# A change to a kernel

A Trainium2 kernel in raw Bass. Each change is traced through the code before it is run; then its result is given, and at the end why.

## The inputs

From the reference program:

~~~python
kernel_name = 'mk_gnn_resnorm_d2_gnn_r8_1ce8ad'
~~~

The reference program's inputs, by name, type and shape:

~~~text
x: float32 [6250, 128]
src: int32 [100000]
dst: int32 [100000]
edge_attr_64: float32 [100000, 64]
edge_weight: float32 [100000]
L0_gnn_We1: float32 [64, 128]
L0_gnn_be1: float32 [128]
L0_gnn_We2: float32 [128, 128]
L0_gnn_be2: float32 [128]
L0_gnn_Wt: float32 [1, 128]
L0_gnn_bt: float32 [128]
L0_gnn_Wn1: float32 [256, 128]
L0_gnn_bn1: float32 [128]
L0_gnn_Wn2: float32 [128, 128]
L0_gnn_bn2: float32 [128]
L1_gnn_W_rel0: float32 [128, 128]
L1_gnn_b_rel0: float32 [128]
L1_gnn_W_root0: float32 [128, 128]
L1_gnn_W_rel1: float32 [128, 128]
L1_gnn_b_rel1: float32 [128]
L1_gnn_W_root1: float32 [128, 128]
~~~

## The kernel

This version passes the check below. Parts that the changes do not touch are left out, as marked.

~~~python
import concourse.bass as bass
from concourse import mybir
from contextlib import ExitStack
def gnn_program(nc, x, src, dst, edge_attr, edge_time, We1, be1, We2, be2, Wt, bt, Wn1, bn1, Wn2, bn2,
                Wr0, br0, Wo0, Wr1, br1, Wo1, out):
    f32, bf16, i32 = mybir.dt.float32, mybir.dt.bfloat16, mybir.dt.int32
    ALU, ACT, AX = mybir.AluOpType, mybir.ActivationFunctionType, mybir.AxisListType
    P = 128
    N, F = x.shape
    E, CH = edge_attr.shape
    NT = -(-N // P)
    NP = NT * P
    WN = P
    NWIN = NP // WN
    TPG = 4
    GE = TPG * P
    NG = -(-E // GE)
    LAST = E - GE
    REPEATED = NG * GE - E
    U = 4
    assert NG % U == 0 and F == P
    HALVES = 2
    CT = 7
    NCH = NT // CT
    CN = CT * P
    BR = 4
    NODE_ROUND = NG // U - 2 - (NCH - 2) * BR
    LAG = 5
    VT = 4
    assert NCH * CT == NT and NCH == 7 and NODE_ROUND > NCH + 2
    TAIL = N - (NT - 1) * P
    EPS = 1e-5
    NOWHERE = float(1 << 20)
    NPH = 3
    table = [nc.dram_tensor(f"table{i}", (NP, F), f32, kind="Internal").ap() for i in range(NPH)]
    ctx = ExitStack()
    with ctx:
        def sb(name, shape, dt=f32):
            return ctx.enter_context(nc.sbuf_tensor(name, shape, dt))
        def bank(name):
            return ctx.enter_context(nc.psum_tensor(name, [P, 512], f32))
        def sem(name):
            return ctx.enter_context(nc.semaphore(name))
        we1, we2 = sb("we1", [CH, P]), sb("we2", [P, P])
        wn1, wn2 = sb("wn1", [P, 2, P]), sb("wn2", [P, P])
        wr = [sb("wr0", [P, P]), sb("wr1", [P, P])]
        wo = [sb("wo0", [P, P]), sb("wo1", [P, P])]
        cols = sb("cols", [P, 4])
        be1_c, be2_c, wt_c, bt_c = (cols[:, i:i + 1] for i in range(4))
        bias_rows = sb("bias_rows", [P, NPH, P])
        bn2_row = sb("bn2_row", [1, P])
        ident = sb("ident", [P, P])
        iota = sb("iota", [P, WN])
        win_base = sb("win_base", [P, NWIN])
        ones = sb("ones", [P, P])
        ones16 = sb("ones16", [P, P], bf16)
        acc_a, acc_b, degree = sb("acc_a", [P, NP]), sb("acc_b", [P, NP]), sb("degree", [P, NP])
        acc = [acc_a, acc_b, acc_a]
        x_rows = acc_b[:, :].rearrange("p (t f) -> p t f", f=F)
        own = sb("own", [P, NT, F])
        GC = HALVES * P * TPG
        dst_abs, dst_rel, src_idx = sb("dst_abs", [P, GC]), sb("dst_rel", [P, GC]), sb("src_idx", [P, GC], i32)
        base_row = sb("base_row", [1, HALVES * P], i32)
        flag = sb("flag", [1, 1], i32)
        prep = own[:, 0:4 * HALVES * TPG, :].rearrange("p t f -> p (t f)").rearrange("p (a h e) -> p a h e", a=4, h=HALVES)
        dst_i, src_i = prep[:, 0].bitcast(i32), prep[:, 1].bitcast(i32)
        dst_g, src_g = prep[:, 2], prep[:, 3]
        lo, hi, base, over = (sb(n, [P, HALVES]) for n in ("lo", "hi", "base", "over"))
        over1, over_f = sb("over1", [P, 1]), sb("over_f", [1, 1])
        past_due = sb("past_due", [P, HALVES, NCH - 1])
        due, late = sb("due", [P, HALVES]), sb("late", [P, HALVES])
        diag = sb("diag", [P, HALVES, P])
        ea = sb("ea", [P, U, TPG, CH])
        tsb = sb("tsb", [P, U, GE])
        eaT, h1, tw, efT = sb("eaT", [CH, 2, GE]), sb("h1", [P, 2, GE]), sb("tw", [P, 2, GE]), sb("efT", [P, 2, GE])
        idx = sb("idx", [P, U, TPG], i32)
        rows = sb("rows", [P, U, TPG, F])
        msg = sb("msg", [P, 2, TPG, F])
        onehot = sb("onehot", [P, 2, TPG, WN])
        rel_w = sb("rel_w", [P, TPG])
        xs, fm = sb("xs", [P, 2, CT, F]), sb("fm", [P, 2, CN])
        nm, done_rows = sb("nm", [P, 2, CT, F]), sb("done_rows", [P, 2, CT, F])
        stats, mv = sb("stats", [P, 2, CT, 6]), sb("mv", [P, 2, CT, 2])
        std, rstd, shift = (sb(n, [P, 2, CT]) for n in ("std", "rstd", "shift"))
        eps_c = sb("eps_c", [P, 1])
        B = [bank(f"bank{i}") for i in range(8)]
        ps_t, ps_h, ps_e, ps_z, ps_s, ps_d = B[:6]
        def pair(i):
            return [B[2 * i], B[2 * i + 1]]
        SPAN = [(0, 4), (4, CT)]
        def width(t):
            return (SPAN[t][1] - SPAN[t][0]) * P
        def in_fm(t):
            return slice(SPAN[t][0] * P, SPAN[t][1] * P)
        def as_rows(bank_ap, t):
            return bank_ap[:, 0:width(t)].rearrange("p (t f) -> p t f", f=F)
        s = {n: sem(n) for n in (
            "weights", "src_in", "dst_in", "src_cast", "src_turned", "src_ready", "dst_turned", "bounds", "edge_pads", "first_weights", "consts", "ident_zero", "zeroed", "prep", "prep_pe", "masked", "lists_ready",
            "idx_ready", "t_done", "a_done", "m1_done", "h_done", "m2_done", "sig_done", "b_done", "m3_done",
            "c_done", "r_done", "oh_done", "seg_done", "acc_done", "gen_rel", "gen_oh", "gen_seg", "gen_acc",
            "link", "passed_SP", "passed_Pool", "passed_PE", "passed_DVE", "acc_a_clear", "own_part", "inverse")}
# ... lines 102 to 110 left out
        def wait(eng, semaphore, value):
            if not isinstance(value, int) or value > 0:
                eng.wait_ge(semaphore, value)
        def wait_alone(eng, semaphore, value):
            wait(eng, semaphore, value)
            if not isinstance(value, int):
                eng.sem_inc(s["passed_" + str(eng.engine).split(".")[-1]], 1)
        def over_chunks(eng, step):
            for c in range(2):
                step(c, c, 0)
            with eng.Fori(1, NCH // 2) as i:
                for u in range(2):
                    step(2 * i + u, u, i)
            step(NCH - 1, (NCH - 1) % 2, (NCH - 1) // 2)
        def over_chunks_unrolled(eng, step):
            for c in range(NCH):
                step(c, c % 2, c // 2)
        def is_chunk(c):
            return not isinstance(c, int) or c < NCH
        def over_steps(eng, step, lags):
            for k in range(2 * U):
                step(k, k % U, k)
            with eng.Fori(2, NG // U) as i:
                for u in range(U):
                    step(i * U + u, u, i)
            for k in range(NG, NG + lags):
                step(k, k % U, k)
        def has(k, lag):
            return not isinstance(k, int) or 0 <= k - lag < NG
        def rows_written(eng, n, c):
            eng.wait_ge(node[n]["rows"], c + 1)
            if n != 1:
                eng.wait_ge(node[n]["rows_v"], c + 1)
        def table_stored(eng, m):
            eng.wait_ge(tables, m + 1)
        def node_blocks(eng, step, first, hook, done):
            def block(c, start, rounds):
                for h in range(2 * U):
                    step((start + h // U) * U + h % U, h % U, start + h // U)
                    hook(c, h)
                if rounds > 2:
                    with eng.Fori(2, rounds) as r:
                        for u in range(U):
                            step((start + r) * U + u, u, start + r)
                done(c)
# ... lines 156 to 159 left out
        def over_steps_and_chunks(eng, step, hook, done, lags):
            for k in range(2 * U):
                step(k, k % U, k)
            with eng.Fori(2, NODE_ROUND) as i:
                for u in range(U):
                    step(i * U + u, u, i)
            node_blocks(eng, step, NODE_ROUND, hook, done)
            for k in range(NG, NG + lags):
                step(k, k % U, k)
        def until_stored(eng, n):
            return lambda c: eng.wait_ge(stored[n + 1][0], 16 * (c + 1))
        block = ctx.enter_context(nc.Block())
        @block.sync
        def _(sp):
            cursor = [0]
            def one(dst_ap, src_ap, semaphore):
                sp.dma_start(dst_ap, src_ap).then_inc(semaphore, 16)
            def load_rows(semaphore, frm, c, u):
                if isinstance(c, int) and c == NCH - 1 and frm.shape[0] < NP:
                    sp.dma_start(xs[:, u, 0:CT - 1, :],
                                 frm[c * CN:c * CN + (CT - 1) * P, :].rearrange("(t p) f -> p t f", p=P)).then_inc(semaphore, 16)
                    sp.dma_start(xs[0:TAIL, u, CT - 1, :], frm[N - TAIL:N, :]).then_inc(semaphore, 16)
                else:
                    sp.dma_start(xs[:, u, :, :],
                                 frm[bass.ds(c * CN, CN), :].rearrange("(t p) f -> p t f", p=P)).then_inc(semaphore, 32)
            def store_rows(m, to, c, u):
                if isinstance(c, int) and c == NCH - 1 and to.shape[0] < NP:
                    sp.dma_start(to[c * CN:c * CN + (CT - 1) * P, :].rearrange("(t p) f -> p t f", p=P),
                                 done_rows[:, u, 0:CT - 1, :]).then_inc(stored[m][u], 16)
                    sp.dma_start(to[N - TAIL:N, :], done_rows[0:TAIL, u, CT - 1, :]).then_inc(stored[m][u], 16)
                else:
                    sp.dma_start(to[bass.ds(c * CN, CN), :].rearrange("(t p) f -> p t f", p=P),
                                 done_rows[:, u, :, :]).then_inc(stored[m][u], 16)
            def load_x(c):
                tiles = CT - (c == NCH - 1)
                sp.dma_start(x_rows[:, c * CT:c * CT + tiles, :],
                             x[c * CN:c * CN + tiles * P, :].rearrange("(t p) f -> p t f", p=P)).then_inc(x_in[c], 16)
            load_x(0)
            one(wn1[:, :, :], Wn1.rearrange("(a k) n -> k a n", a=2), s["first_weights"])
            one(bias_rows[:, 0, :], bn1.rearrange("(a n) -> a n", a=1).to_broadcast((P, P)), s["first_weights"])
            load_x(1)
            sp.wait_ge(s["edge_pads"], 3)
            full = (NG - 1 - P) // 64 * 64
            for to, frm, got in ((src_i, src, "src_in"), (dst_i, dst, "dst_in")):
                one(to[:, 0, :], frm[0:P * GE].rearrange("(q e) -> q e", e=GE), s[got])
                one(to[0:full, 1, :], frm[P * GE:(P + full) * GE].rearrange("(q e) -> q e", e=GE), s[got])
                one(to[full:NG - 1 - P, 1, :], frm[(P + full) * GE:(NG - 1) * GE].rearrange("(q e) -> q e", e=GE), s[got])
                one(to[NG - 1 - P:NG - P, 1, :], frm[LAST:E].rearrange("(q e) -> q e", e=GE), s[got])
                load_x(2 if to is src_i else 3)
            for c in range(4, NCH):
                load_x(c)
            sp.dma_start(x_rows[0:TAIL, NT - 1, :], x[N - TAIL:N, :]).then_inc(x_in[NCH - 1], 16)
            for w, d in ((we1, We1), (we2, We2), (wn2, Wn2), (wr[0], Wr0), (wr[1], Wr1), (wo[0], Wo0), (wo[1], Wo1)):
                one(w[:, :], d, s["weights"])
            for m, v in ((1, br0), (2, br1)):
                one(bias_rows[:, m, :], v.rearrange("(a n) -> a n", a=1).to_broadcast((P, P)), s["weights"])
            one(bn2_row[:, :], bn2.rearrange("(a n) -> a n", a=1), s["weights"])
            for i, v in enumerate((be1, be2, None, bt)):
                one(cols[:, i:i + 1], Wt.rearrange("a n -> n a") if v is None else v.rearrange("(n a) -> n a", a=1), s["weights"])
            def nodes0(c, u, i):
                wait(sp, proj[0]["rows"], c + 1)
                store_rows(0, table[0], c, u)
            over_chunks(sp, nodes0)
            def edges(g, u, i):
                wait(sp, s["t_done"], g - U + 1)
                first = LAST if isinstance(g, int) and g == NG - 1 else g * GE
                sp.dma_start(ea[:, u, :, :], edge_attr[bass.ds(first, GE), :].rearrange("(p j) c -> p j c", j=TPG)).then_inc(ea_in[u], 16)
                wait_alone(sp, s["sig_done"], g - U + 1)
                sp.dma_start(tsb[:, u, :], edge_time[bass.ds(first, GE)].rearrange("(a e) -> a e", a=1).to_broadcast((P, GE))).then_inc(ts_in[u], 16)
            for g in range(U):
                edges(g, g, g)
# ... lines 231 to 233 left out
            def own_loads(m):
                def load_own(c, m=m):
                    wait(sp, proj[m]["rows"], c)
                    load_rows(proj[m]["in0"], table[m], c, 0)
                    if m == 2:
                        load_rows(proj[m]["in1"], table[1], c, 1)
                load_own(0)
                with sp.Fori(1, NCH) as c:
                    load_own(c)
            def store(n, c, u):
                rows_written(sp, n, c)
                store_rows(n + 1, table[n + 1] if n < 2 else out, c, u)
# ... lines 246 to 258 left out
            def sorted_order():
                at = NODE_ROUND + 2
                def rounds(eng_range, start):
                    with sp.Fori(*eng_range) as r:
                        for u in range(U):
                            edges((start + r) * U + u, u, start + r)
# ... lines 265 to 278 left out
                    store(n, NCH - 1, 1)
                    sp.wait_ge(stored[n + 1][0], 16 * (NCH - 1))
                    sp.wait_ge(stored[n + 1][1], 16 * (1 + (n == 2)))
                    sp.sem_inc(tables, 1)
            sp.wait_ge(s["lists_ready"], 1)
            spread = sp.value_load(flag[0:1, 0:1], min_val=0, max_val=1)
            with sp.If(spread == 0):
                sorted_order()
            with sp.Else():
                any_order()
        @block.gpsimd
        def _(pool):
            nc.gpsimd.memset(dst_i[:, 1, :], N).then_inc(s["edge_pads"], 1)
            nc.gpsimd.memset(src_i[:, 1, :], 0).then_inc(s["edge_pads"], 1)
            nc.gpsimd.memset(x_rows[:, NT - 1, :], 0.0).then_inc(s["edge_pads"], 1)
            nc.gpsimd.memset(ident[:, :], 0.0).then_inc(s["ident_zero"], 1)
            pool.wait_ge(s["ident_zero"], 1)
            nc.gpsimd.affine_select(out=ident[:, :], in_=ident[:, :], compare_op=ALU.not_equal, fill=1.0, base=0,
                                    pattern=[[-1, P]], channel_multiplier=1).then_inc(s["consts"], 1)
            nc.gpsimd.memset(ones[:, :], 1.0).then_inc(s["consts"], 1)
            nc.gpsimd.memset(ones16[:, :], 1.0).then_inc(s["consts"], 1)
            nc.gpsimd.iota(iota[:, :], pattern=[[1, WN]], base=0, channel_multiplier=0,
                           allow_small_or_imprecise_dtypes=True).then_inc(s["consts"], 1)
            nc.gpsimd.iota(win_base[:, :], pattern=[[WN, NWIN]], base=0, channel_multiplier=0,
                           allow_small_or_imprecise_dtypes=True).then_inc(s["consts"], 1)
            nc.gpsimd.iota(past_due[:, :, :], pattern=[[P, HALVES], [-BR * U, NCH - 1]], base=1 + LAG - NODE_ROUND * U, channel_multiplier=1,
                           allow_small_or_imprecise_dtypes=True).then_inc(s["consts"], 1)
            nc.gpsimd.memset(eps_c[:, :], EPS).then_inc(s["consts"], 1)
            for a in (acc_a, degree):
                nc.gpsimd.memset(a[:, :], 0.0).then_inc(s["zeroed"], 1)
            pool.wait_ge(s["prep"], 1)
            q = NG - 1 - P
            nc.gpsimd.affine_select(out=dst_g[:, 1, :], in_=dst_g[:, 1, :], compare_op=ALU.is_ge, fill=NOWHERE,
                                    base=GE * 2 * q - REPEATED, pattern=[[1, GE]], channel_multiplier=-GE * 2).then_inc(s["masked"], 1)
            for ph in range(NPH):
                table_stored(pool, ph)
                def group(g, u, i, ph=ph):
                    pool.wait_ge(s["idx_ready"], ph * NG + g + 1)
                    if ph == 0:
                        wait_alone(pool, s["c_done"], g - U + 1)
                    elif not isinstance(g, int) or g >= U:
                        wait_alone(pool, s["seg_done"], ph * NG + g - U + 1)
                    for j in range(TPG):
                        nc.gpsimd.indirect_dma_start(
                            rows[:, u, j, :], None, table[ph][:, :],
                            bass.IndirectOffsetOnAxis(ap=idx[:, u, j:j + 1], axis=0)).then_inc(gathered[u], 16)
# ... lines 325 to 330 left out
        def _(act):
            def stage_idx(ph, g, u, i):
                if not (isinstance(g, int) and g < U):
                    before = ph * (NG // U) + (g // U if isinstance(g, int) else i)
                    act.wait_ge(gathered[u], 16 * TPG * before)
                nc.scalar.copy(idx[:, u, :], src_idx[:, bass.ds(g * TPG, TPG)]).then_inc(s["idx_ready"], 1)
            def turn(m, c, u):
                act.wait_ge(proj[m]["turned"], c + 1)
                wait(act, proj[m]["product"], c - 1 if m == 0 else c)
                for t in range(2):
                    last = nc.scalar.copy(fm[:, u, in_fm(t)], pair(0)[t][:, 0:width(t)])
                last.then_inc(proj[m]["fm"], 1)
            act.wait_ge(s["src_in"], 64)
            nc.scalar.copy(src_g[:, :, :], src_i[:, :, :]).then_inc(s["src_cast"], 1)
            over_chunks(act, lambda c, u, i: turn(0, c, u))
            act.wait_ge(s["weights"], 16 * 14)
            act.wait_ge(s["src_ready"], 1)
            act.wait_ge(s["lists_ready"], 1)
            def step(k, u, i):
                if has(k, 0):
                    stage_idx(0, k, u, i)
                if has(k, 1):
                    g = k - 1
                    act.wait_ge(s["m1_done"], g + 1)
                    wait(act, s["m2_done"], g - 1)
                    nc.scalar.activation(h1[:, (u - 1) % 2, :], ps_h[:, :], ACT.Relu, bias=be1_c).then_inc(s["h_done"], 1)
                if has(k, 2):
                    g = k - 2
                    v = (u - 2) % U
                    use = g // U + 1 if isinstance(g, int) else (i + 1 if u >= 2 else i)
                    act.wait_ge(ts_in[v], 16 * use)
                    wait(act, s["b_done"], g - 1)
                    nc.scalar.activation(tw[:, v % 2, :].rearrange("f (j p) -> f j p", j=TPG),
                                         tsb[:, v, :].rearrange("f (p j) -> f j p", j=TPG),
                                         ACT.Sigmoid, scale=wt_c, bias=bt_c).then_inc(s["sig_done"], 1)
                if has(k, 3):
                    g = k - 3
                    act.wait_ge(s["c_done"], g + 1)
                    m = msg[:, (u - 3) % 2, :, :]
                    nc.scalar.activation(m, m, ACT.Relu).then_inc(s["r_done"], 1)
            def deviations(n, c, v):
                act.wait_ge(node[n]["mv"], c + 1)
                nc.scalar.activation(std[:, v, :], mv[:, v, :, 1], ACT.Sqrt, bias=eps_c[:, :]).then_inc(node[n]["std"], 1)
            def norm(n, c, u, i, next_too=True):
                act.wait_ge(node[n]["shift"], c + 1)
                wait(act, stored[n + 1][u], 16 * i)
                for j in range(VT, CT):
                    last = nc.scalar.activation(done_rows[:, u, j, :], nm[:, u, j, :], ACT.Identity,
                                                scale=rstd[:, u, j:j + 1], bias=shift[:, u, j:j + 1])
                last.then_inc(node[n]["rows"], 1)
                if next_too and is_chunk(c + 1):
                    deviations(n, c + 1, (u + 1) % 2)
            def relu(c, u, i):
                act.wait_ge(node[1]["added"], c + 1)
                wait(act, stored[2][u], 16 * i)
                nc.scalar.activation(done_rows[:, u, :, :], nm[:, u, :, :], ACT.Relu).then_inc(node[1]["rows"], 1)
            def hook_of(n):
                def hook(c, h):
                    if n == 0 and h == 0:
                        act.wait_ge(s["acc_done"], (c * BR + NODE_ROUND) * U - LAG)
                        nc.scalar.copy(fm[:, 0, :], acc_a[:, bass.ds(c * CN, CN)])
                        nc.scalar.copy(fm[0:1, 1, :], degree[0:1, bass.ds(c * CN, CN)]).then_inc(node[0]["lhs"], 1)
                    if n == 1 and h == 3:
                        relu(c, 0, 0)
                    if n != 1 and h == 4:
                        deviations(n, c, 0)
                    if n != 1 and h == 5:
                        norm(n, c, 0, 0, False)
                return hook
            def all_phases(general):
# ... lines 401 to 409 left out
                for ph in (1, 2):
# ... lines 411 to 415 left out
                    def round_(i, ph=ph):
                        for u in range(U):
                            stage_idx(ph, (i + 1) * U + u, u, i + 1)
                        turn(ph, i - 1, 0)
                    round_(1)
                    with act.Fori(2, NCH + 1) as i:
                        round_(i)
                    ahead = NG // U if general else NODE_ROUND + 1
                    with act.Fori(NCH + 2, ahead) as i:
                        for u in range(U):
                            stage_idx(ph, i * U + u, u, i)
                    if not general:
                        def stage(k, u, i, ph=ph):
                            if has(k, 0):
                                stage_idx(ph, k, u, i)
# ... lines 431 to 446 left out
            with act.Else():
                all_phases(True)
        @block.tensor
        def _(pe):
            def transposes(dst_banks, src_of):
                for t in range(2):
                    for j in range(*SPAN[t]):
                        o = (j - SPAN[t][0]) * P
                        last = nc.tensor.transpose(dst_banks[t][:, o:o + P], src_of(j), ident[:, :])
                return last
            pe.wait_ge(s["consts"], 7)
            pe.wait_ge(s["first_weights"], 32)
            def turn(m, c, rows_ap):
                wait(pe, proj[m]["fm"], c)
                transposes(pair(0), rows_ap).then_inc(proj[m]["turned"], 1)
            def product(m, c, u, w):
                pe.wait_ge(proj[m]["fm"], c + 1)
                wait(pe, proj[m]["rows"], c)
                for t in range(2):
                    for j in range(*SPAN[t]):
                        o = (j - SPAN[t][0]) * P
                        last = nc.tensor.matmul(pair(1)[t][:, o:o + P], fm[:, u, j * P:(j + 1) * P], w, start=True, stop=True)
                last.then_inc(proj[m]["product"], 1)
            def turn_lists(lists, banks, signal):
                for h in range(HALVES):
                    for j in range(TPG):
                        v = lists[:, h, :].rearrange("q (p j) -> q j p", j=TPG)[:, j, :]
                        last = nc.tensor.transpose(banks[h][:, j * P:(j + 1) * P], v, ident[:, :])
                last.then_inc(signal, 1)
            def turn_x(c):
                pe.wait_ge(x_in[c], 32 if c == NCH - 1 else 16)
                turn(0, c, lambda j: x_rows[:, c * CT + j, :])
            turn_x(0)
            for c in range(NCH):
                if c + 1 < NCH:
                    turn_x(c + 1)
                product(0, c, c % 2, wn1[:, 0, :])
                if c == 2:
                    pe.wait_ge(s["src_cast"], 1)
                    turn_lists(src_g, [B[4], B[5]], s["src_turned"])
            pe.wait_ge(s["masked"], 1)
            turn_lists(dst_g, [B[6], B[7]], s["dst_turned"])
            pe.wait_ge(s["prep"], 2)
            nc.tensor.transpose(B[0][0:1, 0:P], over1[:, :], ident[:, :])
            for h in range(HALVES):
                nc.tensor.transpose(B[0][0:1, (h + 1) * P:(h + 2) * P], base[:, h:h + 1], ident[:, :])
            for h in range(HALVES):
                last = nc.tensor.matmul(B[1][:, h * P:(h + 1) * P], ones[:, :], diag[:, h, :], start=True, stop=True)
            last.then_inc(s["bounds"], 1)
            pe.wait_ge(s["weights"], 16 * 14)
            pe.wait_ge(s["lists_ready"], 1)
            def segment_sum(ph, k, lag, u, i, general):
                g = k - lag
                v = (u - lag) % U
                seq = ph * NG + g
                if ph == 0:
                    wait_alone(pe, s["r_done"], g + 1)
                    data = msg[:, v % 2, :, :]
                else:
                    use = ph * (NG // U) + (g // U + 1 if isinstance(g, int) else (i + 1))
                    wait_alone(pe, gathered[v], 16 * TPG * use)
                    data = rows[:, v, :, :]
                def window(oh, signal):
                    if ph == 0:
                        for j in range(TPG):
                            half = oh[:, j, :].bitcast(bf16).rearrange("p (n t) -> p t n", t=2)[:, 1, :]
                            nc.tensor.matmul(ps_d[:, 0:WN], ones16[:, :], half, start=(j == 0), stop=(j == TPG - 1))
                    for j in range(TPG):
                        last = nc.tensor.matmul(ps_s[:, 0:WN], data[:, j, :], oh[:, j, :], start=(j == 0), stop=(j == TPG - 1))
                    last.then_inc(signal, 1)
                if general:
                    oh = onehot[:, 0, :, :]
                    with pe.Fori(0, NWIN - 1) as w:
                        pe.wait_ge(s["gen_oh"], seq * NWIN + w + 1)
                        window(oh, s["gen_seg"])
                    pe.wait_ge(s["gen_oh"], seq * NWIN + NWIN)
                    window(oh, s["seg_done"])
                else:
                    pe.wait_ge(s["oh_done"], seq + 1)
                    wait(pe, s["acc_done"], seq)
                    window(onehot[:, v % 2, :, :], s["seg_done"])
            def step_of(general):
                def step(k, u, i):
                    if has(k, 0):
                        use = k // U + 1 if isinstance(k, int) else i + 1
                        pe.wait_ge(ea_in[u], 16 * use)
                        wait_alone(pe, s["a_done"], k)
                        for j in range(TPG):
                            last = nc.tensor.transpose(ps_t[0:CH, j * P:(j + 1) * P], ea[:, u, j, :], ident[:, :])
                        last.then_inc(s["t_done"], 1)
                    if has(k, 1):
                        g = k - 1
                        pe.wait_ge(s["a_done"], g + 1)
                        wait(pe, s["h_done"], g)
                        nc.tensor.matmul(ps_h[:, :], we1[:, :], eaT[:, (u - 1) % 2, :], start=True, stop=True).then_inc(s["m1_done"], 1)
                    if has(k, 2):
                        g = k - 2
                        pe.wait_ge(s["h_done"], g + 1)
                        wait(pe, s["b_done"], g)
                        nc.tensor.matmul(ps_e[:, :], we2[:, :], h1[:, (u - 2) % 2, :], start=True, stop=True).then_inc(s["m2_done"], 1)
                    if has(k, 3):
                        g = k - 3
                        pe.wait_ge(s["b_done"], g + 1)
                        wait(pe, s["c_done"], g)
                        for j in range(TPG):
                            last = nc.tensor.matmul(ps_z[:, j * P:(j + 1) * P], efT[:, (u - 3) % 2, j * P:(j + 1) * P],
                                                    wn1[:, 1, :], start=True, stop=True)
                        last.then_inc(s["m3_done"], 1)
                    if has(k, 4):
                        segment_sum(0, k, 4, u, i, general)
                return step
            def node_products(n):
                def chunk(c, u, i):
                    pe.wait_ge(node[n]["lhs"], c + 1)
                    wait(pe, node[n]["added"], c - 1)
                    for t in range(2):
                        for j in range(*SPAN[t]):
                            o = (j - SPAN[t][0]) * P
                            last = nc.tensor.matmul(pair(u)[t][:, o:o + P], fm[:, u, j * P:(j + 1) * P], wr[n - 1][:, :],
                                                    start=True, stop=True)
                    last.then_inc(node[n]["product"], 1)
                return chunk
            def message_products(c, u, i):
                wait(pe, node[0]["added"], c - 1)
                for t in range(2):
                    for j in range(*SPAN[t]):
                        at = pair(u)[t][:, (j - SPAN[t][0]) * P:(j - SPAN[t][0] + 1) * P]
                        nodes_of = slice(c * CN + j * P, c * CN + (j + 1) * P)
                        nc.tensor.matmul(at, acc_a[:, nodes_of], wn2[:, :], start=True, stop=False)
                        last = nc.tensor.matmul(at, degree[0:1, nodes_of], bn2_row[:, :], start=False, stop=True)
                last.then_inc(node[0]["product"], 1)
            def chunk_products(n, c, u):
                if n > 0 or u == 0:
                    pe.wait_ge(node[n]["lhs"], c + 1)
                for t in range(2):
                    for j in range(*SPAN[t]):
                        at = pair(3)[t][:, (j - SPAN[t][0]) * P:(j - SPAN[t][0] + 1) * P]
                        if n > 0:
                            last = nc.tensor.matmul(at, fm[:, u, j * P:(j + 1) * P], wr[n - 1][:, :], start=True, stop=True)
                            continue
                        if u == 0:
                            sums, degrees = fm[:, 0, j * P:(j + 1) * P], fm[0:1, 1, j * P:(j + 1) * P]
                        else:
                            nodes_of = slice(c * CN + j * P, c * CN + (j + 1) * P)
                            sums, degrees = acc_a[:, nodes_of], degree[0:1, nodes_of]
                        nc.tensor.matmul(at, sums, wn2[:, :], start=True, stop=False)
                        last = nc.tensor.matmul(at, degrees, bn2_row[:, :], start=False, stop=True)
                last.then_inc(node[n]["product"], 1)
            def hook_of(n):
                def hook(c, h):
                    if h == 1:
                        chunk_products(n, c, 0)
                return hook
            def all_phases(general):
                if general:
                    over_steps(pe, step_of(True), 5)
                    pe.wait_ge(s["acc_done"], NG)
                    over_chunks_unrolled(pe, message_products)
# ... lines 605 to 608 left out
                for ph in (1, 2):
                    def step(k, u, i, ph=ph):
                        segment_sum(ph, k, 0, u, i, general)
# ... lines 612 to 614 left out
                    def round_(i, ph=ph, step=step):
                        for u in range(U):
                            step(i * U + u, u, i)
                        pe.wait_ge(proj[ph]["in0"], 32 * i)
                        turn(ph, i - 1, lambda j: xs[:, 0, j, :])
                        product(ph, i - 1, 0, wo[ph - 1][:, :])
                    round_(1)
                    with pe.Fori(2, NCH + 1) as i:
                        round_(i)
                    with pe.Fori(NCH + 1, NG // U if general else NODE_ROUND) as i:
                        for u in range(U):
                            step(i * U + u, u, i)
# ... lines 627 to 629 left out
                    else:
                        node_blocks(pe, step, NODE_ROUND, hook_of(ph), lambda c: None)
                        chunk_products(ph, NCH - 1, 1)
            spread = pe.value_load(flag[0:1, 0:1], min_val=0, max_val=1)
            with pe.If(spread == 0):
                all_phases(False)
            with pe.Else():
                all_phases(True)
        @block.vector
        def _(dve):
            steps = [0]
            def link(ins):
                steps[0] += 1
                ins.then_inc(s["link"], 1)
                dve.wait_ge(s["link"], steps[0])
            def project(m, c, u, before):
# ... lines 646 to 648 left out
                for t in range(2):
                    a, b = SPAN[t]
                    to = done_rows[:, u, a:b, :] if m == 0 else own[:, bass.ds(c * CT + a, b - a), :] if m == 1 else nm[:, 0, a:b, :]
                    last = nc.vector.tensor_tensor(to, as_rows(pair(1)[t], t),
                                                   bias_rows[:, m:m + 1, :].to_broadcast((P, b - a, F)), ALU.add)
                if m == 2:
                    last.then_inc(s["own_part"], 1)
                    dve.wait_ge(s["own_part"], c + 1)
                    dve.wait_ge(proj[2]["in1"], 32 * (c + 1))
                    last = nc.vector.tensor_tensor(own[:, bass.ds(c * CT, CT), :], nm[:, 0, :, :], xs[:, 1, :, :], ALU.add)
                last.then_inc(proj[m]["rows"], 1)
            dve.wait_ge(s["dst_in"], 16 * 4)
# ... lines 661 to 674 left out
            for h in range(HALVES):
                last = nc.vector.tensor_scalar(diag[:, h, :], ident[:, :], base[:, h:h + 1], None, ALU.mult)
            last.then_inc(s["prep"], 1)
            dve.wait_ge(s["first_weights"], 32)
            for c in range(NCH):
                project(0, c, c % 2, c // 2)
                if c == 2:
                    dve.wait_ge(s["src_turned"], 1)
                    for h in range(HALVES):
                        to = src_idx[:, h * P * TPG:(h + 1) * P * TPG].rearrange("p (q j) -> p q j", j=TPG)
                        last = nc.vector.tensor_copy(to, B[4 + h][:, :].rearrange("p (j q) -> p q j", j=TPG))
                    last.then_inc(s["src_ready"], 1)
            dve.wait_ge(s["dst_turned"], 1)
            for h in range(HALVES):
                to = dst_abs[:, h * P * TPG:(h + 1) * P * TPG].rearrange("p (q j) -> p q j", j=TPG)
                last = nc.vector.tensor_copy(to, B[6 + h][:, :].rearrange("p (j q) -> p q j", j=TPG))
            link(last)
            dve.wait_ge(s["bounds"], 1)
            link(nc.vector.tensor_reduce(over_f[:, :], B[0][0:1, 0:P], AX.X, ALU.max))
            nc.vector.tensor_scalar(flag[:, :], over_f[:, :], float(WN), None, ALU.is_ge)
            nc.vector.tensor_copy(base_row[:, :], B[0][0:1, P:(1 + HALVES) * P])
            for h in range(HALVES):
                to, frm = (a[:, h * P * TPG:(h + 1) * P * TPG].rearrange("p (q j) -> p q j", j=TPG) for a in (dst_rel, dst_abs))
                for j in range(TPG):
                    last = nc.vector.tensor_tensor(to[:, :, j], frm[:, :, j], B[1][:, h * P:(h + 1) * P], ALU.subtract)
            last.then_inc(s["lists_ready"], 1)
            dve.wait_ge(s["lists_ready"], 1)
            dve.wait_ge(s["weights"], 16 * 14)
            dve.wait_ge(s["zeroed"], 2)
            def one_hots(seq, cols_ap, v, signal):
                for j in range(TPG):
                    last = nc.vector.tensor_scalar(onehot[:, v, j, :], iota[:, :], cols_ap(j), None, ALU.is_equal)
                last.then_inc(signal, 1)
            def fast_one_hots(ph, g, v):
                wait(dve, s["seg_done"], ph * NG + g - 1)
                one_hots(None, lambda j: dst_rel[:, bass.ds(g * TPG + j, 1)], v % 2, s["oh_done"])
            def fast_add(ph, g, at):
                seq = ph * NG + g
                dve.wait_ge(s["seg_done"], seq + 1)
                wait(dve, s["acc_done"], seq)
                if ph == 0:
                    o = degree[:, bass.ds(at, WN)]
                    nc.vector.tensor_tensor(o, o, ps_d[:, 0:WN], ALU.add)
                o = acc[ph][:, bass.ds(at, WN)]
                nc.vector.tensor_tensor(o, o, ps_s[:, 0:WN], ALU.add).then_inc(s["acc_done"], 1)
            def base_of(g):
                return dve.value_load(base_row[0:1, bass.ds(g, 1)], min_val=0, max_val=NP - WN)
            def all_windows(ph, g):
                seq = ph * NG + g
                def window(w, at, signal, value):
                    nc.vector.tensor_scalar(rel_w[:, :], dst_abs[:, bass.ds(g * TPG, TPG)], win_base[:, bass.ds(w, 1)], None,
                                            ALU.subtract).then_inc(s["gen_rel"], 1)
                    dve.wait_ge(s["gen_rel"], seq * NWIN + w + 1)
                    one_hots(None, lambda j: rel_w[:, j:j + 1], 0, s["gen_oh"])
                    dve.wait_ge(signal, value)
                    if ph == 0:
                        o = degree[:, bass.ds(at, WN)]
                        nc.vector.tensor_tensor(o, o, ps_d[:, 0:WN], ALU.add)
                    o = acc[ph][:, bass.ds(at, WN)]
                    nc.vector.tensor_tensor(o, o, ps_s[:, 0:WN], ALU.add).then_inc(s["gen_acc"], 1)
                    dve.wait_ge(s["gen_acc"], seq * NWIN + w + 1)
                with dve.Fori(0, NWIN - 1) as w:
                    window(w, w * WN, s["gen_seg"], seq * (NWIN - 1) + w + 1)
                window(NWIN - 1, (NWIN - 1) * WN, s["seg_done"], seq + 1)
                dve.sem_inc(s["acc_done"], 1)
            def step_of(general):
                def step(k, u, i):
                    if has(k, 0):
                        dve.wait_ge(s["t_done"], k + 1)
                        wait(dve, s["m1_done"], k - 1)
                        nc.vector.tensor_copy(eaT[:, u % 2, :], ps_t[0:CH, :]).then_inc(s["a_done"], 1)
                    if not general and has(k, 5):
                        fast_add(0, k - 5, base_of(k - 5))
                    if not general and has(k, 3):
                        fast_one_hots(0, k - 3, u - 3)
                    if has(k, 2):
                        g = k - 2
                        dve.wait_ge(s["m2_done"], g + 1)
                        dve.wait_ge(s["sig_done"], g + 1)
                        wait(dve, s["m3_done"], g - 1)
                        nc.vector.scalar_tensor_tensor(out=efT[:, u % 2, :], in0=ps_e[:, :], scalar=be2_c, in1=tw[:, u % 2, :],
                                                       op0=ALU.add, op1=ALU.mult).then_inc(s["b_done"], 1)
                    if has(k, 3):
                        g = k - 3
                        v = (u - 3) % U
                        use = g // U + 1 if isinstance(g, int) else (i + 1 if u == 3 else i)
                        dve.wait_ge(s["m3_done"], g + 1)
                        dve.wait_ge(gathered[v], 16 * TPG * use)
                        wait(dve, s["seg_done"], g - 1)
                        nc.vector.tensor_tensor(msg[:, v % 2, :, :], ps_z[:, :].rearrange("p (j f) -> p j f", j=TPG),
                                                rows[:, v, :, :], ALU.add).then_inc(s["c_done"], 1)
                    if general and has(k, 4):
                        all_windows(0, k - 4)
                return step
            def norm_scale(n, c, u, busy=True):
                dve.wait_ge(node[n]["std"], c + 1)
                nc.vector.reciprocal(rstd[:, u, :], std[:, u, :]).then_inc(node[n]["rstd"], 1)
                dve.wait_ge(node[n]["rstd"], c + 1)
                nc.vector.scalar_tensor_tensor(out=shift[:, u, :], in0=mv[:, u, :, 0], scalar=-1.0, in1=rstd[:, u, :],
                                               op0=ALU.mult, op1=ALU.mult).then_inc(node[n]["shift"], 1)
                if busy:
                    wait(dve, stored[n + 1][u], 16 * (c // 2))
                for j in range(VT):
                    last = nc.vector.tensor_scalar(done_rows[:, u, j, :], nm[:, u, j, :], mv[:, u, j, 0:1], rstd[:, u, j:j + 1],
                                                   ALU.subtract, ALU.mult)
                last.then_inc(node[n]["rows_v"], 1)
            def row_stats(n, c, v):
                wait_alone(dve, node[n]["added"], c + 1)
                for j in range(CT):
                    last = nc.vector.bn_stats(stats[:, v, j, :], nm[:, v, j, :])
                last.then_inc(node[n]["stats"], 1)
            def moments(n, c, v):
                wait_alone(dve, node[n]["stats"], c + 1)
                for j in range(CT):
                    last = nc.vector.bn_aggr(mv[:, v, j, :], stats[:, v, j, :])
                last.then_inc(node[n]["mv"], 1)
            def messages_and_x(c, v, banks):
                dve.wait_ge(node[0]["product"], c + 1)
                for t in range(2):
                    a, b = SPAN[t]
                    last = nc.vector.scalar_tensor_tensor(out=nm[:, v, a:b, :], in0=x_rows[:, bass.ds(c * CT + a, b - a), :], scalar=2.0,
                                                          in1=as_rows(banks[t], t), op0=ALU.mult, op1=ALU.add)
                last.then_inc(node[0]["added"], 1)
            def means(n, c, u):
                nc.vector.tensor_tensor(fm[:, u, :], acc[n][:, bass.ds(c * CN, CN)], degree[:, bass.ds(c * CN, CN)],
                                        ALU.mult).then_inc(node[n]["lhs"], 1)
            def add_own(n, c, v, banks):
                dve.wait_ge(node[n]["product"], c + 1)
                for t in range(2):
                    a, b = SPAN[t]
                    last = nc.vector.tensor_tensor(nm[:, v, a:b, :], as_rows(banks[t], t),
                                                   own[:, bass.ds(c * CT + a, b - a), :], ALU.add)
                last.then_inc(node[n]["added"], 1)
            def inverse_degree(c):
                at = degree[:, bass.ds(c * CN, CN)]
                nc.vector.tensor_scalar(at, at, 1.0, None, ALU.max).then_inc(s["inverse"], 1)
                wait_alone(dve, s["inverse"], 2 * c + 1)
                nc.vector.reciprocal(at, at).then_inc(s["inverse"], 1)
            def nodes_any_order(n):
                def sums(c):
                    v = c % 2 if isinstance(c, int) else None
                    messages_and_x(c, v, pair(v))
                    row_stats(0, c, v)
                    moments(0, c, v)
                def free_means(c, u):
                    wait(dve, node[n]["product"], c - 1)
                    means(n, c, u)
                def free_add(c, v):
                    if n == 1:
                        wait(dve, node[1]["rows"], c - 1)
                    add_own(n, c, v, pair(v))
                    if n == 2:
                        row_stats(2, c, v)
                        moments(2, c, v)
                def nodes0(c, u, i):
                    norm_scale(0, c, u)
                    if is_chunk(c + 1):
                        sums(c + 1)
                def nodes1(c, u, i):
                    if is_chunk(c + 1):
                        free_means(c + 1, (u + 1) % 2)
                    free_add(c, u)
                def nodes2(c, u, i):
                    if is_chunk(c + 2):
                        free_means(c + 2, u)
                    norm_scale(2, c, u)
                    if is_chunk(c + 1):
                        free_add(c + 1, (u + 1) % 2)
# ... lines 843 to 853 left out
            def hook_of(n):
                def hook(c, h):
                    if n > 0 and h == 0:
                        dve.wait_ge(s["acc_done"], (c * BR + NODE_ROUND) * U - LAG + n * NG)
                        means(n, c, 0)
                    if h == 2:
                        (add_own(n, c, 0, pair(3)) if n > 0 else messages_and_x(c, 0, pair(3)))
                    if n != 1 and h == 3:
                        row_stats(n, c, 0)
                    if n != 1 and h == 4:
                        moments(n, c, 0)
                    if n != 1 and h == 5:
                        norm_scale(n, c, 0, False)
                return hook
            def last_chunk(n):
                c = NCH - 1
                if n == 0:
                    messages_and_x(c, 1, pair(3))
                else:
                    means(n, c, 1)
                    add_own(n, c, 1, pair(3))
                if n != 1:
                    row_stats(n, c, 1)
                    moments(n, c, 1)
                    norm_scale(n, c, 1, False)
            def all_phases(general):
                table_stored(dve, 0)
                if general:
                    over_steps(dve, step_of(True), 6)
                    dve.wait_ge(s["acc_done"], NG)
                    nodes_any_order(0)
# ... lines 885 to 889 left out
                for ph in (1, 2):
                    def step(g, u, i, ph=ph):
                        if general:
                            all_windows(ph, g)
                            return
                        fast_one_hots(ph, g, u)
                        if not (isinstance(g, int) and g == 0):
                            fast_add(ph, g - 1, base_of(g - 1))
                    def groups(i, step=step):
                        for u in range(U):
                            step(i * U + u, u, i)
# ... lines 901 to 925 left out
_INS = ['x', 'src', 'dst', 'edge_attr_64', 'edge_weight', 'L0_gnn_We1', 'L0_gnn_be1', 'L0_gnn_We2', 'L0_gnn_be2',
        'L0_gnn_Wt', 'L0_gnn_bt', 'L0_gnn_Wn1', 'L0_gnn_bn1', 'L0_gnn_Wn2', 'L0_gnn_bn2', 'L1_gnn_W_rel0',
        'L1_gnn_b_rel0', 'L1_gnn_W_root0', 'L1_gnn_W_rel1', 'L1_gnn_b_rel1', 'L1_gnn_W_root1']
_OUT = ((6250, 128), 'float32')
def kernel(**inputs):
# ... lines 931 to 936 left out
    for name in _INS:
        a = _np.ascontiguousarray(inputs[name])
        arrays[f"in_{name}"] = a
        args.append(nc.dram_tensor(f"in_{name}", a.shape, _mybir.dt.from_np(a.dtype), kind="ExternalInput").ap())
    shape, dtype = _OUT
    args.append(nc.dram_tensor("out_0", shape, _mybir.dt.from_np(_np.dtype(dtype)), kind="ExternalOutput").ap())
# ... lines 943 to 946 left out
~~~

## The check

Each version is built for the chip and then run in the instruction-level simulator with its race detector on. The run must end, and the outputs must be finite and agree with the reference within bounds. A version can fail by a data race, a semaphore race, a deadlock, NaN or inf, wrong values, a read of memory that it has not written, or a refusal by the build. The simulator fills memory that was never written with NaN and refuses most reads of bytes that still belong to an earlier tile.

## Change 1, to the kernel above

~~~diff
--- before.py
+++ after.py
@@ -27,7 +27,7 @@
     NODE_ROUND = NG // U - 2 - (NCH - 2) * BR
     LAG = 5
     VT = 4
-    assert NCH * CT == NT and NCH == 7 and NODE_ROUND > NCH + 2
+    assert 2 * CH == P and NCH * CT == NT and NCH == 7 and NODE_ROUND > NCH + 2
     TAIL = N - (NT - 1) * P
     EPS = 1e-5
     NOWHERE = float(1 << 20)
@@ -41,7 +41,7 @@
             return ctx.enter_context(nc.psum_tensor(name, [P, 512], f32))
         def sem(name):
             return ctx.enter_context(nc.semaphore(name))
-        we1, we2 = sb("we1", [CH, P]), sb("we2", [P, P])
+        we1, we2 = sb("we1", [2 * CH, P]), sb("we2", [P, P])
         wn1, wn2 = sb("wn1", [P, 2, P]), sb("wn2", [P, P])
         wr = [sb("wr0", [P, P]), sb("wr1", [P, P])]
         wo = [sb("wo0", [P, P]), sb("wo1", [P, P])]
@@ -72,7 +72,7 @@
         diag = sb("diag", [P, HALVES, P])
         ea = sb("ea", [P, U, TPG, CH])
         tsb = sb("tsb", [P, U, GE])
-        eaT, h1, tw, efT = sb("eaT", [CH, 2, GE]), sb("h1", [P, 2, GE]), sb("tw", [P, 2, GE]), sb("efT", [P, 2, GE])
+        eaT, h1, tw, efT = sb("eaT", [2 * CH, 2, GE // 2]), sb("h1", [P, 2, GE]), sb("tw", [P, 2, GE]), sb("efT", [P, 2, GE])
         idx = sb("idx", [P, U, TPG], i32)
         rows = sb("rows", [P, U, TPG, F])
         msg = sb("msg", [P, 2, TPG, F])
@@ -209,7 +209,7 @@
             for c in range(4, NCH):
                 load_x(c)
             sp.dma_start(x_rows[0:TAIL, NT - 1, :], x[N - TAIL:N, :]).then_inc(x_in[NCH - 1], 16)
-            for w, d in ((we1, We1), (we2, We2), (wn2, Wn2), (wr[0], Wr0), (wr[1], Wr1), (wo[0], Wo0), (wo[1], Wo1)):
+            for w, d in ((we1[0:CH, :], We1), (we1[CH:2 * CH, :], We1), (we2, We2), (wn2, Wn2), (wr[0], Wr0), (wr[1], Wr1), (wo[0], Wo0), (wo[1], Wo1)):
                 one(w[:, :], d, s["weights"])
             for m, v in ((1, br0), (2, br1)):
                 one(bias_rows[:, m, :], v.rearrange("(a n) -> a n", a=1).to_broadcast((P, P)), s["weights"])
@@ -343,7 +343,7 @@
             act.wait_ge(s["src_in"], 64)
             nc.scalar.copy(src_g[:, :, :], src_i[:, :, :]).then_inc(s["src_cast"], 1)
             over_chunks(act, lambda c, u, i: turn(0, c, u))
-            act.wait_ge(s["weights"], 16 * 14)
+            act.wait_ge(s["weights"], 16 * 15)
             act.wait_ge(s["src_ready"], 1)
             act.wait_ge(s["lists_ready"], 1)
             def step(k, u, i):
@@ -493,7 +493,7 @@
             for h in range(HALVES):
                 last = nc.tensor.matmul(B[1][:, h * P:(h + 1) * P], ones[:, :], diag[:, h, :], start=True, stop=True)
             last.then_inc(s["bounds"], 1)
-            pe.wait_ge(s["weights"], 16 * 14)
+            pe.wait_ge(s["weights"], 16 * 15)
             pe.wait_ge(s["lists_ready"], 1)
             def segment_sum(ph, k, lag, u, i, general):
                 g = k - lag
@@ -531,14 +531,19 @@
                         use = k // U + 1 if isinstance(k, int) else i + 1
                         pe.wait_ge(ea_in[u], 16 * use)
                         wait_alone(pe, s["a_done"], k)
-                        for j in range(TPG):
-                            last = nc.tensor.transpose(ps_t[0:CH, j * P:(j + 1) * P], ea[:, u, j, :], ident[:, :])
+                        for q in range(TPG // 2):
+                            pair_of = ea[:, u, 2 * q:2 * q + 2, :].rearrange("p j c -> p (j c)")
+                            last = nc.tensor.transpose(ps_t[:, q * P:(q + 1) * P], pair_of, ident[:, :])
                         last.then_inc(s["t_done"], 1)
                     if has(k, 1):
                         g = k - 1
                         pe.wait_ge(s["a_done"], g + 1)
                         wait(pe, s["h_done"], g)
-                        nc.tensor.matmul(ps_h[:, :], we1[:, :], eaT[:, (u - 1) % 2, :], start=True, stop=True).then_inc(s["m1_done"], 1)
+                        for odd in range(2):
+                            on, to = slice(odd * CH, (odd + 1) * CH), ps_h[:, :].rearrange("f (q o p) -> f q o p", o=2, p=P)
+                            last = nc.tensor.matmul(to[:, :, odd, :], we1[on, :],
+                                                    eaT[on, (u - 1) % 2, :].rearrange("c (q p) -> c q p", p=P), start=True, stop=True)
+                        last.then_inc(s["m1_done"], 1)
                     if has(k, 2):
                         g = k - 2
                         pe.wait_ge(s["h_done"], g + 1)
@@ -699,7 +704,7 @@
                     last = nc.vector.tensor_tensor(to[:, :, j], frm[:, :, j], B[1][:, h * P:(h + 1) * P], ALU.subtract)
             last.then_inc(s["lists_ready"], 1)
             dve.wait_ge(s["lists_ready"], 1)
-            dve.wait_ge(s["weights"], 16 * 14)
+            dve.wait_ge(s["weights"], 16 * 15)
             dve.wait_ge(s["zeroed"], 2)
             def one_hots(seq, cols_ap, v, signal):
                 for j in range(TPG):
@@ -742,7 +747,7 @@
                     if has(k, 0):
                         dve.wait_ge(s["t_done"], k + 1)
                         wait(dve, s["m1_done"], k - 1)
-                        nc.vector.tensor_copy(eaT[:, u % 2, :], ps_t[0:CH, :]).then_inc(s["a_done"], 1)
+                        nc.vector.tensor_copy(eaT[:, u % 2, :], ps_t[:, 0:GE // 2]).then_inc(s["a_done"], 1)
                     if not general and has(k, 5):
                         fast_add(0, k - 5, base_of(k - 5))
                     if not general and has(k, 3):
~~~

### Trace

1. The hunks in order.
- Assert: adds `2 * CH == P`.
- `we1`: shape from `[CH, P]` to `[2 * CH, P]`.
- `eaT`: shape from `[CH, 2, GE]` to `[2 * CH, 2, GE // 2]`.
- SP weights loop: two loads of `We1`, into `we1[0:CH, :]` and `we1[CH:2 * CH, :]`; touches semaphore `weights`.
- ACT, PE and DVE waits on `weights`: 14 becomes 15 DMAs.
- PE lag 0: four transposes of [128, CH] into `ps_t[0:CH]` become two of [128, 2*CH] into `ps_t[:, q*P:(q+1)*P]`; bank 0.
- PE lag 1: one matmul into all of `ps_h` becomes two with `on` = partitions 0–63 and 64–127, each writing half of the columns of `ps_h`; bank 1.
- DVE: the copy into `eaT` reads `ps_t[:, 0:GE // 2]` over 128 partitions.

2. Assert and sizes. The input is `edge_attr_64`, and P = 128, so CH = 64 gives 2 * 64 = 128. N = 6250 gives NT = 49 and 7 * 7 = 49. `we1` keeps 512 bytes per partition. `eaT` goes from 2 * 512 * 4 = 4096 to 2 * 256 * 4 = 2048 bytes. Space shrinks.

3. Do the weight counts agree? The loop list now has 8 entries. Then come 2 bias rows, 1 `bn2_row` and 4 columns: 8 + 2 + 1 + 4 = 15 DMAs through `one(...)`, which does `.then_inc(semaphore, 16)`. The total is 240, and the printed waits ask for `16 * 15`. Every increment must have arrived, so both halves of `we1` have landed before PE passes. A leftover wait for 14 would be a partial count, but all three printed waits are changed. `w[:, :]` on a slice is an ordinary slice of [64, 128], matching `We1`.

4. Are the transposes right? `ea[:, u, 2 * q:2 * q + 2, :]` is [128, 2, 64], contiguous, merged to [128, 128]. Transposed, row `o*64 + c`, column p holds tile j = 2q + o, channel c, edge p. q = 0 fills columns 0–127 and q = 1 fills 128–255 of bank 0. Output is fp32 and one bank. Column 256 onward is not read any more: DVE reads `ps_t[:, 0:GE // 2]`, that is 0–255. All 128 partitions of these were just written. `t_done` rides on the second transpose, and DVE waits `t_done` k + 1. MATMULs complete in program order on TensorE, so the first transpose is covered too.

5. Is the reuse of bank 0 and `eaT` still ordered? PE at k waits `a_done` k before writing `ps_t`; at k = 0 no wait is made, at k = 1 it waits for 1. DVE at k waits `m1_done` k − 1: at k = 2 it waits for 1, so group 0's reading of slot 0 has ended. `m1_done` is raised once per group, by the second of the two matmuls, so counts do not drift over the first U = 4 trips, a middle trip (`wait_alone` with a register value) or the last group NG − 1. In `step`, g = k − 1 uses slot `(u - 1) % 2`, and DVE wrote group k − 1 at `(u − 1) % 2`; with U = 4 the parity agrees at u = 0 (−1 % 2 = 1, and u = 3 wrote slot 1).

6. Is the matmul's arithmetic right? `to` is `ps_h` viewed as q = 2, o = 2, p = 128. `to[:, :, odd, :]` addresses columns q*256 + odd*128 + p, which is (2q + odd)*128 + p. That is j*128 + p, the layout which `h1` had. Contracted rows are `we1[0:64]` with `eaT[0:64]`, and `we1[64:128]` with `eaT[64:128]`; each holds the full `We1` and tile parity `odd`. Moving size is 2 * 128 = 256 columns. Start partitions 0 and 64 are permitted by the rule of 0/32/64/96. Values would be those of the reference.

7. Does `start=True` on both destroy the first half? The second matmul clears the status bits of bank 1, not the data. Neither half is accumulated onto later, and ScalarE reads the data only. No loss of values here.

8. Are the two matmuls safe next to each other? The first has K = 64 from SBUF partition 0, so its row position is 0; the second has K = 64 from partition 64, so its row position is 64. Both use the array with 64-row tiles, and both output 128 partitions starting at 0. Both write `ps_h`, which is one bank, B[1], in all four quadrants. Before the loop stand `pe.wait_ge(s["a_done"], g + 1)` and `wait(pe, s["h_done"], g)`; between the two matmuls stands no wait and no other instruction. The first carries no increment that could be waited on.

9. Does the queue order of TensorE close that? In the Trainium skill's page on TensorE, matmuls in different row groups run concurrently, starting about 4 ns apart, though they complete in issue order. In-order completion covers the semaphore on the last one, but it does not separate the writes while both stream. The Trainium skill's page on PSUM says that different row tiles cannot access one PSUM bank at the same time, that software has to order them, and that two TensorE writes from different row tiles of one tiling mode into one bank and quadrant raise a collision at four or more fp32 columns per matmul. Here each writes 256 columns. Disjoint columns do not help, since the conflict is by bank and quadrant.

10. Could the second LDWEIGHTS separate them? The weights of rows 64–127 are a different row group, so that load can be pulled ahead of the first matmul. It is no barrier. Nothing printed orders the pair.

11. Do other instructions of PE already do this? `message_products` puts K = 128 and then K = 1 into one bank, but both start at row 0 and overlap in rows, so they are not two disjoint row tiles. The `we2` matmul after the pair has K = 128 and writes bank 2. `node_products` uses K = 128 throughout. The old `we1` matmul was alone in its bank. So the pair in lag 1 is a new kind of access.

12. Remaining places. ACT reads `ps_h` after `m1_done` g + 1, raised by the last matmul, and PE overwrites after `h_done` g; this link is whole. The DVE copy has one PSUM input and an SBUF output of fp32, both [128, 256]; legal. Bodies of `all_phases`, `any_order` and others are partly left out; the fault does not rest on them, since both forms of `step_of` contain lag 1.

13. Weighing. Sizes, counts, layout and waits between engines close. The one open fault is in the first group: two matmuls of row tiles 0 and 64 write bank B[1] with nothing between them, for 256 columns each. It is met at k = 1, on either branch. The doubt is whether the detector treats two writes of TensorE in different row tiles as unordered, since the values themselves would come out right. The forecast is a PSUM bank conflict.

Verdict before the run: it fails with a data race (chance of passing: 36 in 100).

### Result

The version failed with a data race.

~~~text
PsumBankConflict: PSUM bank conflict (core 0): PE WRITE(bank1) and the earlier PE WRITE(bank1) both use PSUM bank 1, partitions 0-31, and nothing orders them: the earlier instruction is PE instruction #124 and engine PE is only synchronized with PE instructions through #121. PSUM collision: two Tensor Engine matmuls from different row tiles (stationary operands at SBUF partitions 0 and 64, tiling mode 64x128) write the same PSUM bank quadrant (partitions 0-127 and 0-127) without ordering. The PE array runs different row tiles of one tiling mode concurrently; on trn2 this is NRT error 1004 (PSUM_COLLISION) at 4 or more fp32 columns per matmul and silently wrong sums at 1-2 columns.
Prior Instruction I-3172 :  PE Matmult wait:S[a_done]>=1 out=[dt.float32@bank1_set:[[512, 128], [256, 2], [1, 128]]] in=[dt.float32@eaT_set:[[512, 64], [1, 256]], dt.float32@we1_set:[[128, 64], [1, 128]]] start_tensor_calc=True stop_tensor_calc=True tile_size=(64, 128) tile_position=(0, 0) 
Current Instruction I-3173 :  PE Matmult out=[dt.float32@bank1_set+128:[[512, 128], [256, 2], [1, 128]]] in=[dt.float32@eaT_set+32768:[[512, 64], [1, 256]], dt.float32@we1_set+8192:[[128, 64], [1, 128]]] start_tensor_calc=True stop_tensor_calc=True tile_size=(64, 128) tile_position=(64, 0)  update:S[m1_done]++1
~~~

## Trying a fix

Steps 8 and 9 found this: instructions I-3172 and I-3173 are the two `we1` matmuls, at row positions 0 and 64, both writing bank 1. A repair must make the second wait for the first's completion; banks 6 and 7 serve `pair(3)`, so a semaphore is used.

~~~diff
--- before.py
+++ after.py
@@ -97,5 +97,5 @@
         s = {n: sem(n) for n in (
             "weights", "src_in", "dst_in", "src_cast", "src_turned", "src_ready", "dst_turned", "bounds", "edge_pads", "first_weights", "consts", "ident_zero", "zeroed", "prep", "prep_pe", "masked", "lists_ready",
-            "idx_ready", "t_done", "a_done", "m1_done", "h_done", "m2_done", "sig_done", "b_done", "m3_done",
+            "idx_ready", "t_done", "a_done", "m1_half", "m1_done", "h_done", "m2_done", "sig_done", "b_done", "m3_done",
             "c_done", "r_done", "oh_done", "seg_done", "acc_done", "gen_rel", "gen_oh", "gen_seg", "gen_acc",
             "link", "passed_SP", "passed_Pool", "passed_PE", "passed_DVE", "acc_a_clear", "own_part", "inverse")}
@@ -544,4 +544,7 @@
                             last = nc.tensor.matmul(to[:, :, odd, :], we1[on, :],
                                                     eaT[on, (u - 1) % 2, :].rearrange("c (q p) -> c q p", p=P), start=True, stop=True)
+                            if odd == 0:
+                                last.then_inc(s["m1_half"], 1)
+                                pe.wait_ge(s["m1_half"], g + 1)
                         last.then_inc(s["m1_done"], 1)
                     if has(k, 2):
~~~

The first matmul raises `m1_half` once per group on completion, and PE waits for `g + 1` before the second, so the two writes to bank 1 are ordered. The next increment is issued after that wait, so the count is exact in prologue, loop and tail. The next group's first matmul follows `h_done`. The risks are one more semaphore and register wait, and a later fault the conflict hid; layout and values looked right in the trace. Chance of passing: 86 in 100.

The patched version passed the check.

The pass confirms that the ordered pair runs clean and the outputs agree; the patched version was not run on a chip. The patch cures the fault: `pe.wait_ge(s["m1_half"], g + 1)` waits for the first matmul's completion. It gives up the overlap of the two row tiles. "A repair must make the second wait" is too strong: writing one half to a different, free bank would also avoid the collision.

## Why change 1 failed

The Trainium skill's PSUM page decides the case: TensorE writes from different row tiles of one tiling mode may not touch one bank and quadrant at the same time, and software has to order them. Before the change a single `we1` matmul wrote `ps_h` for each group, and `h_done` ordered it against the next group's.

A chip would be harmed too: the page measured error 1004 at four or more fp32 columns per matmul. This kernel on a chip: not run.

The trace in hindsight. The forecast was right. Steps 8 and 9 decided it, and 2 * 128 = 256 columns recounts. Step 13's doubt, "whether the detector treats two writes of TensorE in different row tiles as unordered", is settled: it does. Step 13 claims more than was shown then in "the values themselves would come out right": the failing run stopped at the conflict without comparing values, and the PSUM page says that colliding accesses can lose or corrupt data, so on a chip this is not assured. The patched version passed with the layout of steps 4 and 6 and the weight count of step 3 unchanged, which bears those steps out once the pair is ordered. Step 11's "alone in its bank" holds only for the edge steps: before them, `turn` through `pair(0)` and the `diag` matmuls also write `B[1]`. Step 12 names the left-out bodies; the verdict did not rest on them.

To carry over. When two TensorE matmuls of one tiling mode use different row tiles, check that they do not write the same PSUM bank and quadrant, or that the later one waits for the earlier one's completion, since disjoint columns of one bank do not separate row tiles.
